# A change to a kernel

A Trainium2 kernel in Tile for eight cores. Each change is traced through the code before it is run; then its result is given, and at the end why.

## The inputs

From the reference program:

~~~python
kernel_name = 'mk_metaformer_d1_conv_nchw384_r2_755444'
~~~

The reference program's inputs, by name, type and shape, before any split over the cores:

~~~text
x: bfloat16 [16, 192, 32, 32]
L0_conv_weight: bfloat16 [192, 1, 7, 7]
L0_ffn_W1: bfloat16 [768, 192]
L0_ffn_b1: bfloat16 [768]
L0_ffn_W2: bfloat16 [192, 768]
L0_ffn_b2: bfloat16 [192]
~~~

## The kernel

This version passes the check below.

~~~python
import ml_dtypes
import numpy as np
from concourse import mybir, bass
from concourse.expressions import smax, smin
from concourse.libnrt import PhysicalAddress
from concourse.replica_groups import get_dma_mask_from_physical, logical_to_physical_core_id
bf = mybir.dt.bfloat16
f32 = mybir.dt.float32
AF = mybir.ActivationFunctionType
OP = mybir.AluOpType
AX = mybir.AxisListType
G8 = [list(range(8))]
EPS = 1e-5
QB = 128.0
QC = float(np.float32(128.0 - 1e-5))
def input_shard_spec():
    return {}
def _loc(q, node):
    return PhysicalAddress.from_phys(logical_to_physical_core_id(q, node), node_id=node)
def kernel(tc, ins, outs):
    nc = tc.nc
    x, out = ins["x"], outs[0]
    wc, W1, b1, W2, b2 = (ins[k] for k in ("L0_conv_weight", "L0_ffn_W1", "L0_ffn_b1", "L0_ffn_W2", "L0_ffn_b2"))
    h = np.arange(768)
    oh1 = np.zeros((128, 6, 5), np.float32)
    for g in range(5):
        oh1[:, :, g] = (h // 153 == g).astype(np.float32).reshape(6, 128).T
    ohT1 = np.stack([(h // 153 == g).astype(np.float32) for g in range(5)])
    val1 = (h < 765).astype(np.float32).reshape(6, 128).T.copy()
    r2 = np.arange(192)
    oh2 = np.zeros((96, 2, 5), np.float32)
    for g in range(5):
        oh2[:, :, g] = (r2 // 38 == g).astype(np.float32).reshape(2, 96).T
    ohT2 = np.stack([(r2 // 38 == g).astype(np.float32) for g in range(5)])
    val2 = (r2 < 190).astype(np.float32).reshape(2, 96).T.copy()
    ind = np.zeros((112, 14), np.float32)
    for p in range(112):
        ind[p, p % 14] = 1.0
    NB = 128 + 30 + 10 + 14
    pb = np.zeros((128, NB), np.float32)
    pb[:, 0:128] = np.eye(128)
    pb[:, 128:158] = oh1.reshape(128, 30)
    pb[:96, 158:168] = oh2.reshape(96, 10)
    pb[:112, 168:182] = ind
    pk = np.zeros((128, NB + 8), np.float32)
    pk[:, 0:NB] = pb
    pk[:, NB : NB + 6] = val1
    pk[:96, NB + 6 : NB + 8] = val2
    pkT = np.concatenate([ohT1, ohT2], axis=1)
    mk = np.zeros((8, 9), np.float32)
    mk3 = np.zeros((8, 3, 32), np.float32)
    for p in range(8):
        hf = p // 4
        mk[p, 4 * hf : 4 * hf + 4] = 1.0
        mk[p, 8] = 1.0 - hf
        mk3[p, 0, 4 * hf : 4 * hf + 4] = 1.0
        mk3[p, 1, 16:24] = 1.0
        mk3[p, 2, 24:28] = 1.0
    t_pk = nc.inline_tensor(pk, name="tpk")
    t_pkT = nc.inline_tensor(pkT, name="tpkT")
    t_one = nc.inline_tensor(np.ones((14, 3072), ml_dtypes.bfloat16), name="tone")
    t_mk = nc.inline_tensor(mk, name="tmk")
    t_mk3 = nc.inline_tensor(mk3, name="tmk3")
    t_mk2 = nc.inline_tensor(mk3[0, 1:3, 16:32].copy(), name="tmk2")
    wq = nc.dram_tensor("wq_scratch", [192, 27, 8], bf, kind="Internal")
    with (
        tc.sbuf_pool(name="sb", bufs=1) as P1,
        tc.sbuf_pool(name="wk", bufs=2) as P2,
        tc.psum_pool(name="psC", bufs=3) as PC,
        tc.psum_pool(name="psS", bufs=1) as PS,
        tc.psum_pool(name="psM", bufs=4) as PM,
    ):
        def mm():
            return PM.tile([128, 512], f32, name="mm")
        def small():
            return PS.tile([128, 512], f32, name="sm")
        def place(e):
            pid = e.partition_id()
            half = (pid // 4).with_bounds(min_val=0, max_val=1)
            rb = (pid % 4).with_bounds(min_val=0, max_val=3)
            start = smin(smax(8 * rb - 3, 0), 18).with_bounds(min_val=0, max_val=18)
            eoff = (6 + start - 8 * rb).with_bounds(min_val=0, max_val=6)
            return pid, half, start, eoff
        pid_s, half_s, start_s, eoff_s = place(nc.sync)
        pid_g, half_g, start_g, eoff_g = place(nc.gpsimd)
        wt = P1.tile([96, 2, 49], bf, name="wt")
        nc.scalar.dma_start(out=wt[:], in_=wc[:, :, :, :].rearrange("(t p) o i j -> p t (o i j)", t=2))
        pkt = P1.tile([128, NB + 8], f32, name="pkt")
        nc.scalar.dma_start(out=pkt[:], in_=t_pk[:, :])
        nhalf = P1.tile([128, 8], f32, name="nhalf")
        nc.vector.memset(nhalf[:], -0.5)
        dmy = P1.tile([128, 8], f32, name="dmy")
        nc.vector.memset(dmy[:], 1.0)
        nc.scalar.activation(dmy[:], dmy[:], AF.Sqrt)
        base3 = [9 * half_s, 9 * half_s + 3]
        base1 = [2 * half_s + 6, 8 * half_s + 7]
        xr = []
        def load_x(q):
            t = P1.tile([112, 4, 24, 32], bf, name=f"xr{q}")
            xr.append(t)
            for c in range(8):
                for b0, nb, sl in ((base3[q], 3, 0), (base1[q], 1, 3)):
                    src = x[bass.ds(b0, nb), :, bass.ds(start_s, 14), :].rearrange("b (g c) r w -> c r (b g) w", c=8)[c]
                    nc.sync.dma_start(out=t[14 * c : 14 * c + 14, sl : sl + nb].rearrange("p b g w -> p (b g) w"), in_=src)
        load_x(0)
        stg = P1.tile([128, 12288], bf, name="y1")
        w1 = stg[:, 0:1152].rearrange("p (t c) -> p t c", t=6)
        w2 = stg[0:96, 1152:2688].rearrange("p (t c) -> p t c", t=2)
        sg1 = stg[:, 2688:3852].rearrange("p (t c) -> p t c", t=6)
        sg2 = stg[0:96, 3852:5388].rearrange("p (t c) -> p t c", t=2)
        pktT = P1.tile([5, 960], f32, name="pktT")
        xw = [P1.tile([126, 24, 32, 4], bf, name=f"xw{q}") for q in range(2)]
        xh = [P1.tile([126, 24, 38, 4], bf, name=f"xh{q}") for q in range(2)]
        nc.sync.dma_start(out=xw[0][112:126].rearrange("p g w b -> p (g w b)"), in_=t_one[:, :])
        nc.sync.dma_start(out=w1, in_=W1[:, :].rearrange("(t p) c -> p t c", p=128))
        nc.sync.dma_start(out=w2, in_=W2[:, :].rearrange("(t p) c -> p t c", p=96))
        nc.sync.dma_start(out=pktT[:], in_=t_pkT[:, :])
        load_x(1)
        nc.sync.dma_start(out=xw[1][112:126].rearrange("p g w b -> p (g w b)"), in_=t_one[:, :])
        wpad = P1.tile([96, 2, 27, 8], bf, name="wpad")
        nc.vector.memset(wpad[:], 0.0)
        nc.vector.memset(wpad[:, :, 13:14, 7:8], 1.0)
        T = P1.tile([126, 24, 8, 64], bf, name="T")
        nc.gpsimd.memset(xh[0][:, :, 0:3, :], 0.0)
        nc.gpsimd.memset(xh[0][:, :, 35:38, :], 0.0)
        nc.vector.memset(T[0:112, 0:8], 0.0)
        nc.gpsimd.memset(T[0:112, 8:24], 0.0)
        wt4 = wt[:].rearrange("p t (i j) -> p t i j", j=7)
        wa = P1.tile([96, 2, 7, 7], f32, name="wa")
        wb = P1.tile([96, 2, 7, 7], f32, name="wb")
        wc4 = P1.tile([96, 2, 7, 7], f32, name="wc4")
        for i in range(7):
            nc.vector.tensor_tensor(wa[:, :, i, :], wt4[:, :, i, :], wt4[:, :, :, 6 - i], OP.add)
        for i in range(7):
            nc.vector.tensor_copy(wb[:, :, i, :], wa[:, :, :, 6 - i])
        for i in range(7):
            nc.vector.tensor_tensor(wc4[:, :, i, :], wa[:, :, i, :], wb[:, :, :, 6 - i], OP.add)
        nc.vector.tensor_scalar(wpad[:, :, 10:17, 0:7], wc4[:], 0.25, None, OP.mult)
        nc.gpsimd.dma_start(out=wq[:, :, :].rearrange("(t p) e d -> p t (e d)", t=2), in_=wpad[:].rearrange("p t e d -> p t (e d)"))
        s_ = wq[:, bass.ds(eoff_g, 21), :]
        nc.gpsimd.dma_start(out=T[112:126].rearrange("p g c f -> p (g c) f"), in_=bass.AP(tensor=s_.tensor, offset=s_.offset, ap=[[8, 14], [216, 192], [1, 64]]))
        for c in range(8):
            s_ = wq[:, bass.ds(eoff_g, 21), :].rearrange("(g c) e d -> c g (e d)", c=8)[c]
            nc.gpsimd.dma_start(out=T[14 * c : 14 * c + 14, :, c, :], in_=bass.AP(tensor=s_.tensor, offset=s_.offset, ap=[[8, 14], [8 * 216, 24], [1, 64]]))
        nc.gpsimd.memset(xh[1][:, :, 0:3, :], 0.0)
        nc.gpsimd.memset(xh[1][:, :, 35:38, :], 0.0)
        cb = P1.tile([128, NB], bf, name="cb")
        nc.vector.tensor_copy(cb[:], pkt[:, 0:NB])
        idb = cb[:, 0:128]
        idf = pkt[:, 0:128]
        indb = cb[0:112, 168:182]
        ones3 = P1.tile([3, 128], f32, name="ones3")
        nc.vector.memset(ones3[:], 1.0)
        mkt = P1.tile([128, 9], f32, name="mkt")
        mk3t = P1.tile([3, 32], f32, name="mk3t")
        mk2t = P1.tile([2, 16], f32, name="mk2t")
        W1A = P1.tile([96, 768], bf, name="W1A")
        W1B = P1.tile([98, 768], bf, name="W1B")
        W2T = P1.tile([128, 6, 2, 96], bf, name="W2T")
        b2b = P1.tile([96, 2], bf, name="b2b")
        b2c = P1.tile([96, 2], f32, name="b2c")
        with nc.allow_non_contiguous_dma(reason="bias columns"):
            nc.gpsimd.dma_start(out=sg1[:, :, 192:193], in_=b1[:].rearrange("(t p o) -> p t o", p=128, o=1))
            nc.gpsimd.dma_start(out=b2b[:], in_=b2[:].rearrange("(t p) -> p t", p=96))
        nc.gpsimd.dma_start(out=mkt[:], in_=t_mk[bass.ds(pid_g, 1), :].partition_broadcast(128))
        nc.gpsimd.dma_start(out=mk3t[:], in_=t_mk3[bass.ds(pid_g, 1), :, :].rearrange("o p f -> p (o f)"))
        nc.gpsimd.dma_start(out=mk2t[:], in_=t_mk2[:, :])
        xA = P1.tile([96, 8, 256], bf, name="xA")
        xB = P1.tile([98, 8, 256], bf, name="xB")
        NI = [3, 3, 2]
        Gt = [P1.tile([96, 8, 2, n, 256], bf, name=f"G{i}") for i, n in enumerate(NI)]
        NX = [1, 3, 1, 1, 2]
        lg = [P1.tile([n, 1], f32, name=f"lg{k}") for k, n in enumerate(NX)]
        gam = [P1.tile([n, 8], f32, name=f"gam{k}") for k, n in enumerate(NX)]
        with tc.collective(replica_groups=G8, shared_outs=[t[:] for t in gam + Gt], sems=8) as cc, tc.manual_schedule():
            sems = cc.sems
            def send_out(s):
                G = Gt[s]
                src = G[:, 0].rearrange("p h i f -> p (h i f)")
                for arm in tc.SwitchCoreId([mybir.EngineType.Pool], n=128):
                    rank = arm.logical % 8
                    base = arm.logical - rank
                    tgt = _loc(base, arm.node_id_4)
                    if rank != 0:
                        mask = get_dma_mask_from_physical(arm.pa.phys, tgt.phys)
                        dst = G[:, rank].rearrange("p h i f -> p (h i f)")
                        cc.remote_dma(dst, src, remote_sem=sems[5 + s], pid=tgt.pnc, routing_id=tgt.rid, dma_engine_mask=mask)
                    else:
                        n = 0
                        for r in range(1, 8):
                            sp = _loc(base + r, arm.node_id_4)
                            n += bin(get_dma_mask_from_physical(sp.phys, arm.pa.phys)).count("1")
                        cc.wait_inc(sems[5 + s], n, acquire=[G[:]])
                with tc.If(pid_s == 0):
                    for hf in range(2):
                        if s < 2:
                            b0 = 9 * hf + 3 * s
                            o = out[b0 : b0 + 3]
                        else:
                            o = out[6:8] if hf == 0 else out[8:16:7]
                        for i in range(NI[s]):
                            for hh in range(2):
                                nc.sync.dma_start(out=o[i, 96 * hh : 96 * hh + 96].rearrange("c (b r) w -> c b (r w)", b=4), in_=G[:, 4 * hf : 4 * hf + 4, hh, i, :])
            def exch_send(k, pmx, P):
                n = NX[k]
                tp = small()
                nc.tensor.transpose(tp[0:n, 0:P], pmx, idf[0:P, 0:P])
                nc.vector.tensor_reduce(lg[k][:], tp[0:n, 0:P], AX.X, OP.max)
                return cc.remote_dma_broadcast_einops(gam[k][:], lg[k][:], remote_sem=sems[k], repeat="R p c -> S p (R c)")
            def exch_recv(k, inc, name):
                n = NX[k]
                cc.wait_inc(sems[k], inc, acquire=[gam[k][:]])
                gm = P2.tile([3, 4, 8], f32, name="gm")
                bp = small()
                if n == 1:
                    nc.vector.tensor_tensor(gm[0:1, 0], gam[k][:], mkt[0:1, 0:8], OP.mult)
                    nb, no = 8, 1
                elif n == 3:
                    nc.vector.tensor_tensor(gm[:], gam[k][:].unsqueeze(1).to_broadcast([3, 4, 8]), mk3t[:].rearrange("p (a b) -> p a b", b=8), OP.mult)
                    nb, no = 32, 2
                else:
                    nc.vector.tensor_tensor(gm[0:2, 0:2], gam[k][:].unsqueeze(1).to_broadcast([2, 2, 8]), mk2t[:].rearrange("p (a b) -> p a b", b=8), OP.mult)
                    nb, no = 16, 1
                nc.tensor.matmul(bp[:, 0:nb], lhsT=ones3[0:n, :], rhs=gm[0:n, 0 : nb // 8].rearrange("p a b -> p (a b)"), start=True, stop=True)
                gx = P2.tile([128, 2], f32, name="gx")
                nc.vector.tensor_reduce(gx[:, 0:no], bp[:, 0:nb].rearrange("p (o f) -> p o f", o=no), AX.X, OP.max)
                ga = P2.tile([128, 2], f32, name="ga")
                nc.vector.tensor_scalar(ga[:, 0:no], gx[:, 0:no], EPS, 1.0 / QB, OP.add, OP.mult)
                gb = P2.tile([128, 2], f32, name="gb")
                nc.vector.scalar_tensor_tensor(gb[:, 0:no], gx[:, 0:no], 1.0 / QC, ga[:, 0:no], OP.mult, OP.max)
                sc = P1.tile([128, 2], f32, name="sc" + name)
                nc.vector.reciprocal(sc[:, 0:no], gb[:, 0:no])
                return sc
            fr = {}
            def front_a(q):
                xsq = P1.tile([112, 24, 32, 4], bf, name="xsq")
                nc.scalar.activation(xsq[:].rearrange("p g w b -> p b g w"), xr[q][:], AF.Square)
                xo = xw[q][0:112].rearrange("p g w b -> p b g w")
                nc.vector.tensor_copy(xo[:, :, 0:16], xr[q][:, :, 0:16])
                nc.gpsimd.tensor_copy(xo[:, :, 16:24], xr[q][:, :, 16:24])
                fr[q] = xsq
            def front_b(q):
                xwf = xw[q][:].rearrange("p g w b -> p g (w b)")
                xsf = fr[q][:].rearrange("p g w b -> p g (w b)")
                ps = small()
                for g in range(24):
                    nc.tensor.matmul(ps[:, 0:14], lhsT=xwf[0:112, g, :], rhs=indb, start=(g == 0), stop=(g == 23))
                for g in range(24):
                    nc.tensor.matmul(ps[:, 16:30], lhsT=xsf[:, g, :], rhs=indb, start=(g == 0), stop=(g == 23))
                fr[q] = ps
            def front_c(q):
                ps = fr[q]
                m = P2.tile([128, 14], f32, name="m")
                nc.vector.tensor_scalar(m[:], ps[:, 0:14], 1.0 / 192, None, OP.mult)
                m2 = P2.tile([128, 14], f32, name="m2")
                nc.vector.tensor_tensor(m2[:], m[:], m[:], OP.mult)
                v = P2.tile([128, 14], f32, name="v")
                nc.vector.scalar_tensor_tensor(v[:], ps[:, 16:30], 1.0 / 192, m2[:], OP.mult, OP.subtract)
                v2 = P2.tile([128, 14], f32, name="v2")
                nc.vector.tensor_scalar(v2[:], v[:], 0.0, 1e-6, OP.max, OP.add)
                sd = P2.tile([128, 14], f32, name="sd")
                nc.scalar.activation(sd[:], v2[:], AF.Sqrt)
                r = P2.tile([128, 14], f32, name="r")
                nc.vector.reciprocal(r[:], sd[:])
                rb = P2.tile([128, 126], bf, name="rb")
                nc.vector.tensor_copy(rb[:, 0:112].rearrange("p (a b) -> p a b", b=14), r[:].unsqueeze(1).to_broadcast([128, 8, 14]))
                nc.vector.scalar_tensor_tensor(rb[:, 112:126], m[:], -1.0, r[:], OP.mult, OP.mult)
                fr[q] = rb
            def front_d(q):
                pr = small()
                nc.tensor.matmul(pr[0:126, 0:128], lhsT=fr[q][:], rhs=idb, start=True, stop=True)
                RM = P2.tile([126, 1, 128], bf, name="RM")
                nc.scalar.copy(RM[:, 0], pr[0:126, 0:128])
                xwf = xw[q][:].rearrange("p g w b -> p g (w b)")
                xhf = xh[q][:].rearrange("p g w b -> p g (w b)")
                for h_ in range(2):
                    gs_ = slice(12 * h_, 12 * h_ + 12)
                    nc.vector.tensor_tensor(xhf[:, gs_, 12:140], xwf[:, gs_], RM[:].to_broadcast([126, 12, 128]), OP.mult)
            tt = P1.tile([128, 2, 8, 194], bf, name="tt")
            def conv(q, b):
                xwf = xw[q][:].rearrange("p g w b -> p g (w b)")
                xhf = xh[q][:].rearrange("p g w b -> p g (w b)")
                pc = PC.tile([128, 512], f32, name="pc")
                for g in range(8 * b, 8 * b + 8):
                    o = pc[:, (g % 8) * 64 : (g % 8) * 64 + 64]
                    Tg = T[:, g].rearrange("p c (o d) -> p c o d", d=8)
                    for d in range(8):
                        if d < 7:
                            l, rr = xhf[:, g, 4 * d : 4 * d + 128], Tg[:, :, :, d]
                        else:
                            l, rr = xwf[0:112, g, :], Tg[0:112, :, :, d]
                        nc.tensor.matmul(o, lhsT=l, rhs=rr, start=(d == 0), stop=(d == 7))
                nc.scalar.copy(tt[:, q, :, 64 * b : 64 * b + 64], pc[:].rearrange("p (k r) -> p r k", r=8))
            def ln2_a(q):
                st = P2.tile([128, 8, 6], f32, name="st")
                mv = P2.tile([128, 8, 2], f32, name="mv")
                for rw in range(8):
                    nc.vector.bn_stats(st[:, rw, :], tt[:, q, rw, 0:192])
                for rw in range(8):
                    nc.vector.bn_aggr(mv[:, rw, :], st[:, rw, :])
                ve = P2.tile([128, 8], f32, name="ve")
                nc.vector.tensor_scalar(ve[:], mv[:, :, 1], 1e-5, None, OP.add)
                rs = P2.tile([128, 8], f32, name="rs")
                nc.gpsimd.tensor_tensor(rs[:], ve[:], nhalf[:], OP.pow)
                nc.vector.tensor_scalar(tt[:, q, :, 193], mv[:, :, 0], -1.0, None, OP.mult)
                nc.vector.tensor_tensor(tt[:, q, :, 192], ve[:], rs[:], OP.mult)
                rsb = P2.tile([128, 8], bf, name="rsb")
                nc.vector.tensor_copy(rsb[:], rs[:])
                dg = P2.tile([128, 8, 128], bf, name="dg")
                nc.vector.tensor_tensor(dg[:], idb.unsqueeze(1).to_broadcast([128, 8, 128]), rsb[:].unsqueeze(2).to_broadcast([128, 8, 128]), OP.mult)
                fr[q] = dg
            def ln2_b(q):
                dg = fr[q]
                for rh in range(2):
                    for hh in range(2):
                        P, xo = (96, xA) if hh == 0 else (98, xB)
                        dst = xo[:, 4 * q : 4 * q + 4].rearrange("p b (r w) -> p r b w", r=8)
                        pt = mm()
                        for j in range(4):
                            r_ = 4 * rh + j
                            nc.tensor.matmul(pt[0:P, 128 * j : 128 * j + 128], lhsT=tt[:, q, 7 - r_, 96 * hh : 96 * hh + P], rhs=dg[:, 7 - r_].rearrange("p (w b) -> p b w", b=4), start=True, stop=True)
                        i_ = pt[0:P].rearrange("p (r b w) -> p r b w", r=4, b=4)
                        if hh == 0:
                            nc.scalar.copy(dst[:, 4 * rh : 4 * rh + 4], i_)
                        else:
                            nc.vector.tensor_copy(dst[:, 4 * rh : 4 * rh + 4], i_)
            y1s = []
            mxs = P1.tile([128, 2, 4], f32, name="mxs")
            mxp = P1.tile([128, 2, 2, 4], f32, name="mxp")
            def ffn1(q):
                y1v = y1s[q]
                for bk in range(2):
                    ra = xA[:, 4 * q + 2 * bk : 4 * q + 2 * bk + 2, :].rearrange("p b f -> p (b f)")
                    rb_ = xB[:, 4 * q + 2 * bk : 4 * q + 2 * bk + 2, :].rearrange("p b f -> p (b f)")
                    for t in range(6):
                        py = mm()
                        nc.tensor.matmul(py[:], lhsT=W1A[:, 128 * t : 128 * t + 128], rhs=ra, start=True, stop=False)
                        nc.tensor.matmul(py[:], lhsT=W1B[:, 128 * t : 128 * t + 128], rhs=rb_, start=False, stop=True)
                        nc.scalar.copy(y1v[:, t, 512 * bk : 512 * bk + 512], py[:])
                        if t % 3 == 2:
                            th = t // 3
                            nc.vector.tensor_reduce(mxp[:, q, th, 2 * bk : 2 * bk + 2], y1v[:, 3 * th : 3 * th + 3, 512 * bk : 512 * bk + 512].rearrange("p t (b f) -> p b t f", b=2), AX.XY, OP.max, apply_absolute_value=True)
                nc.vector.tensor_tensor(mxs[:, q], mxp[:, q, 0], mxp[:, q, 1], OP.max)
            SETS = [[(0, 0, 2, 0), (0, 2, 1, 2)], [(1, 0, 2, 0), (1, 2, 1, 2)], [(0, 3, 1, 0), (1, 3, 1, 1)]]
            def ffn2(s, sc):
                G = Gt[s]
                for q, b0, nb, gi in SETS[s]:
                    f0, n = 256 * b0, 256 * nb
                    hv = y1s[q][:, :, f0 : f0 + n]
                    nc.scalar.activation(hv, hv, AF.Gelu, scale=sc)
                    for hh in range(2):
                        p2 = mm()
                        for k in range(6):
                            nc.tensor.matmul(p2[0:96, 0:n], lhsT=W2T[:, k, hh, :], rhs=y1s[q][:, k, f0 : f0 + n], start=(k == 0), stop=(k == 5))
                        nc.scalar.activation(G[:, 0, hh, gi : gi + nb, :], p2[0:96, 0:n].rearrange("p (b f) -> p b f", b=nb), AF.Identity, bias=b2c[:, hh : hh + 1])
                ni = NI[s]
                pmx = P2.tile([128, 3], f32, name="pmx")
                if s < 2:
                    nc.vector.tensor_reduce(pmx[0:96, 0:1], G[:, 0], AX.XYZ, OP.max, apply_absolute_value=True)
                    return exch_send(2 + s, pmx[0:96, 0:1], 96)
                nc.vector.tensor_reduce(pmx[0:96, 0:2], G[:, 0].rearrange("p h i f -> p i h f"), AX.XY, OP.max, apply_absolute_value=True)
                return exch_send(4, pmx[0:96, 0:2], 96)
            idp = idb.rearrange("p (w b) -> p b w", b=4)
            def final(s, sc):
                G = Gt[s]
                for q, b0, nb, gi in SETS[s]:
                    for hh in range(2):
                        tf = mm()
                        tfv = tf[0:96, 0 : 256 * nb].rearrange("p (b r w) -> p r b w", b=nb, r=8)
                        for r_ in range(8):
                            nc.tensor.matmul(tfv[:, r_], lhsT=tt[:, q, 7 - r_, 96 * hh : 96 * hh + 96], rhs=idp[:, b0 : b0 + nb], start=True, stop=True)
                        g_ = G[:, 0, hh, gi : gi + nb, :]
                        nc.vector.scalar_tensor_tensor(g_, g_, sc if q == 0 or s < 2 else sc2z[0:96, 0:1], tf[0:96, 0 : 256 * nb].rearrange("p (b f) -> p b f", b=nb), OP.mult, OP.add)
                send_out(s)
            gs = P1.tile([5, 4], f32, name="gs")
            nm = P1.tile([128, 8], f32, name="nm")
            rsum = P1.tile([128, 6], f32, name="rsum")
            def weights_a():
                pm = small()
                for t in range(6):
                    nc.tensor.matmul(pm[0:5, 0:192], lhsT=cb[:, 128 + 5 * t : 133 + 5 * t], rhs=w1[:, t, :], start=(t == 0), stop=(t == 5))
                nc.vector.tensor_reduce(gs[:, 0:1], pm[0:5, 0:192], AX.X, OP.add)
                pm = small()
                for j in range(4):
                    t, f = j // 2, j % 2
                    nc.tensor.matmul(pm[0:5, 0:384], lhsT=cb[0:96, 158 + 5 * t : 163 + 5 * t], rhs=w2[:, t, 384 * f : 384 * f + 384], start=(j == 0), stop=(j == 3))
                nc.vector.tensor_reduce(gs[:, 1:2], pm[0:5, 0:384], AX.X, OP.add)
                nc.vector.tensor_scalar(gs[:, 2:3], gs[:, 0:1], -1.0 / (153 * 192), None, OP.mult)
                nc.vector.tensor_scalar(gs[:, 3:4], gs[:, 1:2], -1.0 / (38 * 768), None, OP.mult)
            def weights_b():
                pm = small()
                for t in range(6):
                    nc.tensor.matmul(pm[:, t : t + 1], lhsT=pktT[:, 128 * t : 128 * t + 128], rhs=gs[:, 2:3], start=True, stop=True)
                for t in range(2):
                    nc.tensor.matmul(pm[0:96, 6 + t : 7 + t], lhsT=pktT[:, 768 + 96 * t : 864 + 96 * t], rhs=gs[:, 3:4], start=True, stop=True)
                nc.vector.tensor_copy(nm[:, 0:6], pm[:, 0:6])
                nc.vector.tensor_copy(nm[0:96, 6:8], pm[0:96, 6:8])
                nc.vector.tensor_copy(b2c[:], b2b[:])
            def signs1():
                for t in range(6):
                    nc.scalar.activation(sg1[:, t, 0:192], w1[:, t, :], AF.Sign, bias=nm[:, t : t + 1], scale=pkt[:, NB + t : NB + t + 1], accum_out=rsum[:, t : t + 1])
                nc.vector.tensor_copy(sg1[:, :, 193], rsum[:])
            def signs2():
                for t in range(2):
                    nc.scalar.activation(sg2[:, t, :], w2[:, t, :], AF.Sign, bias=nm[0:96, 6 + t : 7 + t], scale=pkt[0:96, NB + 6 + t : NB + 7 + t])
            def w1_t():
                for part in range(2):
                    P, dst = (96, W1A) if part == 0 else (98, W1B)
                    for hf in range(2):
                        pt = mm()
                        for j in range(3):
                            nc.tensor.matmul(pt[0:P, 128 * j : 128 * j + 128], lhsT=sg1[:, 3 * hf + j, 96 * part : 96 * part + P], rhs=idb, start=True, stop=True)
                        nc.vector.tensor_copy(dst[:, 384 * hf : 384 * hf + 384], pt[0:P, 0:384])
            def w2_t():
                for hh in range(2):
                    for hf in range(2):
                        pt = mm()
                        for j in range(3):
                            k = 3 * hf + j
                            nc.tensor.matmul(pt[:, 96 * j : 96 * j + 96], lhsT=sg2[:, hh, 128 * k : 128 * k + 128], rhs=cb[0:96, 0:96], start=True, stop=True)
                        nc.vector.tensor_copy(W2T[:, 3 * hf : 3 * hf + 3, hh, :], pt[:, 0:288].rearrange("p (k f) -> p k f", k=3))
            front_a(0)
            front_b(0)
            front_c(0)
            front_d(0)
            weights_a()
            front_a(1)
            conv(0, 0)
            conv(0, 1)
            front_b(1)
            front_c(1)
            conv(0, 2)
            front_d(1)
            weights_b()
            ln2_a(0)
            signs1()
            signs2()
            conv(1, 0)
            conv(1, 1)
            conv(1, 2)
            w1_t()
            w2_t()
            y1t = P1.tile([128, 12288], bf, name="y1")
            y1s += [y1t[:, 6144 * q : 6144 * q + 6144].rearrange("p (t f) -> p t f", t=6) for q in range(2)]
            ln2_b(0)
            ffn1(0)
            pm0 = P2.tile([128, 3], f32, name="pmx")
            nc.vector.tensor_reduce(pm0[:, 0:1], mxs[:, 0, 0:3], AX.X, OP.max)
            ln2_a(1)
            i0 = exch_send(0, pm0[:, 0:1], 128)
            ln2_b(1)
            ffn1(1)
            pm1 = P2.tile([128, 3], f32, name="pmx")
            nc.vector.tensor_reduce(pm1[:, 0:1], mxs[:, 1, 0:3], AX.X, OP.max)
            nc.vector.tensor_copy(pm1[:, 1:3], mxs[:, :, 3])
            i1 = exch_send(1, pm1[:], 128)
            sA = exch_recv(0, i0, "A")
            j0 = ffn2(0, sA[:, 0:1])
            sB = exch_recv(1, i1, "B")
            j1 = ffn2(1, sB[:, 0:1])
            sC = exch_recv(2, j0, "C")
            final(0, sC[0:96, 0:1])
            j2 = ffn2(2, sB[:, 1:2])
            sD = exch_recv(3, j1, "D")
            final(1, sD[0:96, 0:1])
            sE = exch_recv(4, j2, "E")
            sc2z = P1.tile([128, 1], f32, name="sc2z")
            nc.vector.tensor_tensor(sc2z[:], sE[:, 0:1], mkt[:, 8:9], OP.mult)
            final(2, sE[0:96, 0:1])
~~~

## The check

Each version is built for the chip and then run in the instruction-level simulator with its race detector on. The run must end, and the outputs must be finite and agree with the reference within bounds. A version can fail by a data race, a semaphore race, a deadlock, NaN or inf, wrong values, a read of memory that it has not written, or a refusal by the build. The simulator fills memory that was never written with NaN and refuses most reads of bytes that still belong to an earlier tile. Tile gives a tile its slot at its first write; tiles of one tag take their slots in the order in which the code first writes them, while other ready work may be reordered; a deadlock over slots is found when the kernel is built.

## Change 1, to the kernel above

~~~diff
--- before.py
+++ after.py
@@ -121,10 +121,11 @@
         nc.vector.memset(wpad[:], 0.0)
         nc.vector.memset(wpad[:, :, 13:14, 7:8], 1.0)
         T = P1.tile([126, 24, 8, 64], bf, name="T")
-        nc.gpsimd.memset(xh[0][:, :, 0:3, :], 0.0)
-        nc.gpsimd.memset(xh[0][:, :, 35:38, :], 0.0)
-        nc.vector.memset(T[0:112, 0:8], 0.0)
-        nc.gpsimd.memset(T[0:112, 8:24], 0.0)
+        nc.vector.memset(T[0:112, 0:7], 0.0)
+        nc.gpsimd.memset(T[0:112, 16:24], 0.0)
+        for q in range(2):
+            nc.gpsimd.memset(xh[q][:, :, 0:3, :], 0.0)
+            nc.gpsimd.memset(xh[q][:, :, 35:38, :], 0.0)
         wt4 = wt[:].rearrange("p t (i j) -> p t i j", j=7)
         wa = P1.tile([96, 2, 7, 7], f32, name="wa")
         wb = P1.tile([96, 2, 7, 7], f32, name="wb")
@@ -136,14 +137,14 @@
         for i in range(7):
             nc.vector.tensor_tensor(wc4[:, :, i, :], wa[:, :, i, :], wb[:, :, :, 6 - i], OP.add)
         nc.vector.tensor_scalar(wpad[:, :, 10:17, 0:7], wc4[:], 0.25, None, OP.mult)
-        nc.gpsimd.dma_start(out=wq[:, :, :].rearrange("(t p) e d -> p t (e d)", t=2), in_=wpad[:].rearrange("p t e d -> p t (e d)"))
-        s_ = wq[:, bass.ds(eoff_g, 21), :]
-        nc.gpsimd.dma_start(out=T[112:126].rearrange("p g c f -> p (g c) f"), in_=bass.AP(tensor=s_.tensor, offset=s_.offset, ap=[[8, 14], [216, 192], [1, 64]]))
+        nc.scalar.dma_start(out=wq[:, :, :].rearrange("(t p) e d -> p t (e d)", t=2), in_=wpad[:].rearrange("p t e d -> p t (e d)"))
+        nc.vector.memset(T[0:112, 7:16], 0.0)
+        pid_a, half_a, start_a, eoff_a = place(nc.scalar)
+        s_ = wq[:, bass.ds(eoff_a, 21), :]
+        nc.scalar.dma_start(out=T[112:126].rearrange("p g c f -> p (g c) f"), in_=bass.AP(tensor=s_.tensor, offset=s_.offset, ap=[[8, 14], [216, 192], [1, 64]]))
         for c in range(8):
-            s_ = wq[:, bass.ds(eoff_g, 21), :].rearrange("(g c) e d -> c g (e d)", c=8)[c]
-            nc.gpsimd.dma_start(out=T[14 * c : 14 * c + 14, :, c, :], in_=bass.AP(tensor=s_.tensor, offset=s_.offset, ap=[[8, 14], [8 * 216, 24], [1, 64]]))
-        nc.gpsimd.memset(xh[1][:, :, 0:3, :], 0.0)
-        nc.gpsimd.memset(xh[1][:, :, 35:38, :], 0.0)
+            s_ = wq[:, bass.ds(eoff_a, 21), :].rearrange("(g c) e d -> c g (e d)", c=8)[c]
+            nc.scalar.dma_start(out=T[14 * c : 14 * c + 14, :, c, :], in_=bass.AP(tensor=s_.tensor, offset=s_.offset, ap=[[8, 14], [8 * 216, 24], [1, 64]]))
         cb = P1.tile([128, NB], bf, name="cb")
         nc.vector.tensor_copy(cb[:], pkt[:, 0:NB])
         idb = cb[:, 0:128]
@@ -236,8 +237,7 @@
                 xsq = P1.tile([112, 24, 32, 4], bf, name="xsq")
                 nc.scalar.activation(xsq[:].rearrange("p g w b -> p b g w"), xr[q][:], AF.Square)
                 xo = xw[q][0:112].rearrange("p g w b -> p b g w")
-                nc.vector.tensor_copy(xo[:, :, 0:16], xr[q][:, :, 0:16])
-                nc.gpsimd.tensor_copy(xo[:, :, 16:24], xr[q][:, :, 16:24])
+                nc.vector.tensor_copy(xo, xr[q][:])
                 fr[q] = xsq
             def front_b(q):
                 xwf = xw[q][:].rearrange("p g w b -> p g (w b)")
@@ -342,18 +342,25 @@
                             nc.vector.tensor_reduce(mxp[:, q, th, 2 * bk : 2 * bk + 2], y1v[:, 3 * th : 3 * th + 3, 512 * bk : 512 * bk + 512].rearrange("p t (b f) -> p b t f", b=2), AX.XY, OP.max, apply_absolute_value=True)
                 nc.vector.tensor_tensor(mxs[:, q], mxp[:, q, 0], mxp[:, q, 1], OP.max)
             SETS = [[(0, 0, 2, 0), (0, 2, 1, 2)], [(1, 0, 2, 0), (1, 2, 1, 2)], [(0, 3, 1, 0), (1, 3, 1, 1)]]
-            def ffn2(s, sc):
+            def gelu(s, i, sc):
+                q, b0, nb, gi = SETS[s][i]
+                hv = y1s[q][:, :, 256 * b0 : 256 * (b0 + nb)]
+                nc.scalar.activation(hv, hv, AF.Gelu, scale=sc)
+            def ffn2(s, i):
+                q, b0, nb, gi = SETS[s][i]
+                f0, n = 256 * b0, 256 * nb
+                for hh in range(2):
+                    p2 = mm()
+                    for k in range(6):
+                        nc.tensor.matmul(p2[0:96, 0:n], lhsT=W2T[:, k, hh, :], rhs=y1s[q][:, k, f0 : f0 + n], start=(k == 0), stop=(k == 5))
+                    o = Gt[s][:, 0, hh, gi : gi + nb, :]
+                    p2v = p2[0:96, 0:n].rearrange("p (b f) -> p b f", b=nb)
+                    if hh == 0:
+                        nc.scalar.activation(o, p2v, AF.Identity, bias=b2c[:, hh : hh + 1])
+                    else:
+                        nc.vector.tensor_scalar(o, p2v, b2c[:, hh : hh + 1], None, OP.add)
+            def ymax(s):
                 G = Gt[s]
-                for q, b0, nb, gi in SETS[s]:
-                    f0, n = 256 * b0, 256 * nb
-                    hv = y1s[q][:, :, f0 : f0 + n]
-                    nc.scalar.activation(hv, hv, AF.Gelu, scale=sc)
-                    for hh in range(2):
-                        p2 = mm()
-                        for k in range(6):
-                            nc.tensor.matmul(p2[0:96, 0:n], lhsT=W2T[:, k, hh, :], rhs=y1s[q][:, k, f0 : f0 + n], start=(k == 0), stop=(k == 5))
-                        nc.scalar.activation(G[:, 0, hh, gi : gi + nb, :], p2[0:96, 0:n].rearrange("p (b f) -> p b f", b=nb), AF.Identity, bias=b2c[:, hh : hh + 1])
-                ni = NI[s]
                 pmx = P2.tile([128, 3], f32, name="pmx")
                 if s < 2:
                     nc.vector.tensor_reduce(pmx[0:96, 0:1], G[:, 0], AX.XYZ, OP.max, apply_absolute_value=True)
@@ -376,11 +383,11 @@
             nm = P1.tile([128, 8], f32, name="nm")
             rsum = P1.tile([128, 6], f32, name="rsum")
             def weights_a():
-                pm = small()
+                pm = mm()
                 for t in range(6):
                     nc.tensor.matmul(pm[0:5, 0:192], lhsT=cb[:, 128 + 5 * t : 133 + 5 * t], rhs=w1[:, t, :], start=(t == 0), stop=(t == 5))
                 nc.vector.tensor_reduce(gs[:, 0:1], pm[0:5, 0:192], AX.X, OP.add)
-                pm = small()
+                pm = mm()
                 for j in range(4):
                     t, f = j // 2, j % 2
                     nc.tensor.matmul(pm[0:5, 0:384], lhsT=cb[0:96, 158 + 5 * t : 163 + 5 * t], rhs=w2[:, t, 384 * f : 384 * f + 384], start=(j == 0), stop=(j == 3))
@@ -388,7 +395,7 @@
                 nc.vector.tensor_scalar(gs[:, 2:3], gs[:, 0:1], -1.0 / (153 * 192), None, OP.mult)
                 nc.vector.tensor_scalar(gs[:, 3:4], gs[:, 1:2], -1.0 / (38 * 768), None, OP.mult)
             def weights_b():
-                pm = small()
+                pm = mm()
                 for t in range(6):
                     nc.tensor.matmul(pm[:, t : t + 1], lhsT=pktT[:, 128 * t : 128 * t + 128], rhs=gs[:, 2:3], start=True, stop=True)
                 for t in range(2):
@@ -421,47 +428,60 @@
                         nc.vector.tensor_copy(W2T[:, 3 * hf : 3 * hf + 3, hh, :], pt[:, 0:288].rearrange("p (k f) -> p k f", k=3))
             front_a(0)
             front_b(0)
+            weights_a()
             front_c(0)
             front_d(0)
-            weights_a()
             front_a(1)
             conv(0, 0)
-            conv(0, 1)
             front_b(1)
             front_c(1)
+            conv(0, 1)
+            front_d(1)
+            nc.scalar.activation(dmy[:], dmy[:], AF.Gelu)
             conv(0, 2)
-            front_d(1)
             weights_b()
             ln2_a(0)
             signs1()
+            conv(1, 0)
             signs2()
-            conv(1, 0)
             conv(1, 1)
             conv(1, 2)
             w1_t()
+            ln2_b(0)
             w2_t()
             y1t = P1.tile([128, 12288], bf, name="y1")
             y1s += [y1t[:, 6144 * q : 6144 * q + 6144].rearrange("p (t f) -> p t f", t=6) for q in range(2)]
-            ln2_b(0)
+            ln2_a(1)
             ffn1(0)
             pm0 = P2.tile([128, 3], f32, name="pmx")
             nc.vector.tensor_reduce(pm0[:, 0:1], mxs[:, 0, 0:3], AX.X, OP.max)
-            ln2_a(1)
+            ln2_b(1)
             i0 = exch_send(0, pm0[:, 0:1], 128)
-            ln2_b(1)
             ffn1(1)
+            sA = exch_recv(0, i0, "A")
             pm1 = P2.tile([128, 3], f32, name="pmx")
             nc.vector.tensor_reduce(pm1[:, 0:1], mxs[:, 1, 0:3], AX.X, OP.max)
             nc.vector.tensor_copy(pm1[:, 1:3], mxs[:, :, 3])
             i1 = exch_send(1, pm1[:], 128)
-            sA = exch_recv(0, i0, "A")
-            j0 = ffn2(0, sA[:, 0:1])
+            gelu(0, 0, sA[:, 0:1])
+            gelu(0, 1, sA[:, 0:1])
+            ffn2(0, 0)
             sB = exch_recv(1, i1, "B")
-            j1 = ffn2(1, sB[:, 0:1])
+            gelu(1, 0, sB[:, 0:1])
+            ffn2(0, 1)
+            j0 = ymax(0)
+            gelu(1, 1, sB[:, 0:1])
+            ffn2(1, 0)
+            gelu(2, 0, sB[:, 1:2])
+            ffn2(1, 1)
             sC = exch_recv(2, j0, "C")
+            j1 = ymax(1)
             final(0, sC[0:96, 0:1])
-            j2 = ffn2(2, sB[:, 1:2])
+            gelu(2, 1, sB[:, 1:2])
+            ffn2(2, 0)
+            ffn2(2, 1)
             sD = exch_recv(3, j1, "D")
+            j2 = ymax(2)
             final(1, sD[0:96, 0:1])
             sE = exch_recv(4, j2, "E")
             sc2z = P1.tile([128, 1], f32, name="sc2z")
~~~

### Trace

**Step 1. Hunks in order.**
1. `T` zeroing: Vector takes groups 0:7, Pool 16:24. The `xh` edge memsets for both q move here, on Pool.
2. The `wq` write and nine `T` loads move from the Pool queue to the Activation queue, with `eoff_a` from a third `place`. `T[0:112, 7:16]` is zeroed on Vector between write and loads.
3. `front_a`: one Vector copy replaces a Vector plus Pool pair into `xw[q]`.
4. `ffn2` is split into `gelu`, `ffn2`, `ymax`. The hh=1 bias add moves to Vector.
5. `weights_a` and `weights_b` take tag "mm" instead of "sm".
6. The call sequence is reordered, and a Gelu on `dmy` is added.

**Step 2. Is all of `T` zeroed, and before the loads?** The ranges 0:7, 7:16 and 16:24 cover groups 0 to 23 on partitions 0:112. Partitions 112:126 come wholly from the first load: 14 rows × 192 × 64 elements against 24·8·64 = 192·64. The per-channel loads write `T[14 * c : 14 * c + 14, :, c, :]`: c=0 gives 0:14, c=3 gives 42:56, c=7 gives 98:112. Each overlaps memset bytes and follows all three memsets in the text, so Tile's write-after-write tracking on tile `T` orders them. `conv` finds no unwritten element.

**Step 3. Are the moved DMAs legal on the Activation queue?** The Trainium skill's DMA page makes a DMA issued from ACT hardware-generated, forbids it a cast, and caps each engine at 65,535 descriptors. `wpad`, `wq` and `T` are all bf16, so there is no cast. The largest load has 14·192 = 2688 runs of 128 bytes, far under the cap. Destination partitions stay in dim 0. The offset expression must live on the issuing engine, and `place(nc.scalar)` creates `eoff_a` there. Its bounds 0 to 6 plus 21 give at most 27, the size of dim 1 of `wq`. The farthest read in a channel starts at (6+13)·8 and spans 64, ending at 216, exactly one channel.

**Step 4. Is the `wq` write ordered before its reads?** The same DMA page warns that sharing a queue does not order a write and a later read; a completion wait is needed. The printed code has no explicit wait, so the order rests on Tile's dependency tracking of DRAM accesses. The reads go through a hand-built `bass.AP` that keeps `s_.tensor`, so the tensor identity is preserved for that tracking. These lines sit before `tc.manual_schedule()`, where Tile generates the semaphores. No printed line shows tracking of an Internal DRAM tensor, so a residual risk remains; nothing in the hunk removes a wait either.

**Step 5. Could the Activation queue block itself?** The DMAs wait on `wpad` (Vector) and the `T` memsets (Vector, Pool). None of these needs a later Activation instruction: the `wt` load and the initial Sqrt come earlier. No cycle forms.

**Step 6. `xh` and `xw`.** Columns 0:3 and 35:38 of both `xh` are zeroed; `front_d` writes flat 12:140, which is columns 3 to 34. All 38 columns are therefore written. The new copy has shape [112, 4, 24, 32] on both sides, three free dims, with both operands in SBUF. Rows 112:126 of `xw` still come from `t_one`. The coverage is complete.

**Step 7. The single "sm" slot.** `front_b(0)` leaves `ps` live until `front_c(0)`. `weights_a` now sits between them. Had it kept `small()`, its first matmul would wait on a release that comes later. It now says `pm = mm()`, so that cycle does not exist. Then `pr` of `front_d(0)` is evacuated before `front_b(1)`, whose `ps` is consumed by `front_c(1)`; the intervening `conv(0, 1)` comes after that and uses tag "pc". `pr` of `front_d(1)` follows. In the tail each `tp` is consumed by its reduce, each `bp` by its reduce in `exch_recv`, with no other `small()` between. The banks remain 3+1+4 = 8.

**Step 8. The "mm" slots and start flags.** `weights_a` uses two tiles, each read by Vector right away. In `weights_b` eight single-shot matmuls share a bank; each start clears bits, not data, per the PSUM page, and nothing accumulates afterwards. Each `p2` is evacuated before the next of its call is written, or rotates over four slots whose readers are earlier in program order.

**Step 9. Tag "y1", one slot.** `w1`, `w2`, `sg1` and `sg2` live in `stg`. Its last readers are `w1_t()` and `w2_t()`, before `y1t = P1.tile(...)`. The first write of `y1t` is in `ffn1(0)`; `ln2_a(1)` between them touches neither. `ln2_b(0)` moved ahead of `w2_t()` but uses only `tt`, `dg`, `xA`, `xB` and its "mm" tiles.

**Step 10. `fr` and the two-slot tags.** `fr[1]` goes xsq, ps, rb, then dg at `ln2_a(1)`, after `front_d(1)` has used rb. `fr[0]` is dg at `ln2_a(0)`, used in `ln2_b(0)`. "dg" has two slots for two tiles. `ln2_a(0)` follows `conv(0, 2)`; `ln2_a(1)` follows `conv(1, 2)`. "pmx" is used five times; the third, in `ymax(0)`, reuses the slot of `pm0`, whose transpose ran in `exch_send(0)`. All readers precede.

**Step 11. Does a gelu destroy something still needed?** `gelu(0, 0)` overwrites images 0 and 1 of `y1s[0]` after `ffn1(0)` took its maxima. `gelu(2, 0)` takes image 3 of q=0 with `sB[:, 1:2]`, available since `exch_recv(1)`. Every `ffn2(s, i)` follows its `gelu(s, i)`: (1,1) before `ffn2(1, 1)`, (2,1) before `ffn2(2, 0)` and `ffn2(2, 1)`. `ymax(0)`, `ymax(1)` and `ymax(2)` each follow both parts of their set, and each `final(s)` follows `ymax(s)`, so the maximum is of unscaled values.

**Step 12. The new Vector bias add.** `tensor_scalar(o, p2v, b2c[:, hh : hh + 1], None, OP.add)` has one PSUM tensor input, a [96,1] fp32 pointer scalar, and a bf16 SBUF output. The one-PSUM-input limit holds, and `b2c` is written in `weights_b`. It computes the same sum as Identity with bias.

**Step 13. Exchange order across cores.** The order per core is send 0, recv 0, send 1, recv 1, send 2, recv 2, send 3, output 0, recv 3, send 4, output 1, recv 4, output 2. Each receive needs only peers' matching send, already earlier on every core. The root's wait on `sems[5]` needs others' output 0, which depends on no receive later than recv 2. Distinct semaphores serve each k and s. No circular wait appears.

**Step 14. The Gelu on `dmy`.** `dmy` holds sqrt(1)=1, so the result is finite. It follows the last Sqrt in `front_c(1)`; the activation page says the compiler places table loads, so a wrong table is not an issue.

**Step 15. Weighing.** No certain fault was found. The riskiest new access is the `wq` read on the Activation queue, ordered by Tile's tracking through `tensor=s_.tensor`; the likeliest failure there would be a data race. The slot hazard in the reorder is closed by `pm = mm()`. The forecast is that this version should pass.

Verdict before the run: it passes the check (chance of passing: 84 in 100).

### Result

The version passed the check.

## Why change 1 passed

A near version deadlocked:

~~~text
concourse.bass_interp.DeadlockException: Deadlock detected!
Tile sm_310 (needed by I-311, InstMatmult from kernel.py::388) is waiting for a slot of tag 'sm' (without tag= or offset=, a tile's tag is its name) of pool 'psS' (bufs=1); all of that tag's slots are held by sm_261.
If the tiles on a line above must be live at the same time, raise bufs= for their tag or give some of them another tag.
Core 0, ins I-312, InstMatmult from kernel.py::388 deadlocked waiting for instruction I-311, InstMatmult from kernel.py::388 to start in instruction I-312
[cut]
~~~

From that version to this one:

~~~diff
--- before.py
+++ after.py
@@ -384,9 +384,9 @@
             rsum = P1.tile([128, 6], f32, name="rsum")
             def weights_a():
-                pm = small()
+                pm = mm()
                 for t in range(6):
                     nc.tensor.matmul(pm[0:5, 0:192], lhsT=cb[:, 128 + 5 * t : 133 + 5 * t], rhs=w1[:, t, :], start=(t == 0), stop=(t == 5))
                 nc.vector.tensor_reduce(gs[:, 0:1], pm[0:5, 0:192], AX.X, OP.add)
-                pm = small()
+                pm = mm()
                 for j in range(4):
                     t, f = j // 2, j % 2
@@ -396,5 +396,5 @@
                 nc.vector.tensor_scalar(gs[:, 3:4], gs[:, 1:2], -1.0 / (38 * 768), None, OP.mult)
             def weights_b():
-                pm = small()
+                pm = mm()
                 for t in range(6):
                     nc.tensor.matmul(pm[:, t : t + 1], lhsT=pktT[:, 128 * t : 128 * t + 128], rhs=gs[:, 2:3], start=True, stop=True)
~~~

The fragile place is the pool `psS`, tag `sm`, `bufs=1`. The change puts `weights_a()` between `front_b(0)` and `front_c(0)`. `front_b(0)` ends with `fr[q] = ps`, a tile of tag `sm` that is still to be read by `front_c(0)`: `ps[:, 0:14]` and `ps[:, 16:30]`. Only those reads can free the slot.

In the near version `weights_a` begins with `pm = small()`. Its first matmul needs the only slot, while the readers that would release it come later in program order. The message fits: `sm_310`, needed by a matmul, waits for a slot and "all of that tag's slots are held by sm_261". Counted from the hunk header, `kernel.py::388` is the first `nc.tensor.matmul` in `weights_a`, so `sm_310` is its first `pm`; the only `sm` tile written before it is `ps` of `front_b(0)`, so that is `sm_261`.

With `pm = mm()` the two tiles of `weights_a` go to `psM`, four slots, each read by a `tensor_reduce` in the same function. The rule, from the message and Tile's slot allocation: tiles of one tag live together may not outnumber `bufs`.

In the passing kernel before the change `small()` was safe there, because `weights_a()` came after `front_d(0)`, when both `ps` and `pr` had been read. `weights_b` calls `mm()` too; at its new place no `sm` tile is pending, so that line is not what the deadlock turned on.

The trace in hindsight. The forecast was right. Step 7 decided it: it saw `ps` live across `weights_a`, predicted the cycle that `small()` would make, and closed it with `pm = mm()`. Recounted: 14·192 = 2688 runs of 128 bytes; 13·8 + 6·8 + 64 = 216; 3 + 1 + 4 = 8 banks; five `pmx` tiles, the third in `ymax(0)` on the slot of `pm0`.

Step 4 rested on the builder tracking the Internal DRAM tensor `wq`, which no printed line shows; for this build the clean run of the race detector settles that doubt. How the chip behaves was not run.

To carry over. When a call is moved between the writer and the reader of a tile, count the live tiles of every tag the moved call allocates against that tag's `bufs`; with one slot and the order fixed by `tc.manual_schedule()`, a tile whose reader stands on its engine behind work of the moved call that needs the slot blocks the moved call for good.
